# A change to a kernel

A Trainium2 kernel in raw Bass for eight cores. Each change is traced through the code before it is run; then its result is given, and at the end why.

## The inputs

From the reference program:

~~~python
kernel_name = 'mk_sandwich_d1_jaxref_2048_f50f7f'
~~~

The reference program's inputs, by name, type and shape, before any split over the cores:

~~~text
L0_attn_x: float32 [4, 4096, 2048]
L0_attn_wq: float32 [2048, 2048]
L0_attn_wk: float32 [2048, 2048]
L0_attn_wv: float32 [2048, 2048]
L0_attn_wo: float32 [2048, 2048]
L0_attn_fq1_w: float32 [128, 128]
L0_attn_fq1_b: float32 [128]
L0_attn_fq2_w: float32 [128, 128]
L0_attn_fq2_b: float32 [128]
L0_attn_fk1_w: float32 [128, 128]
L0_attn_fk1_b: float32 [128]
L0_attn_fk2_w: float32 [128, 128]
L0_attn_fk2_b: float32 [128]
L0_attn_norm_w: float32 [128]
L0_ffn_pweight: float32 [2048, 2048, 4]
L0_ffn_nweight: float32 [2048, 2048, 4]
L0_ffn_exps: float32 [4]
L0_ffn_bexps: float32 [4]
L0_ffn_mask_weight: float32 [4]
L0_ffn_scale: float32 [1]
L0_ffn_pbias: float32 [2048, 4]
L0_ffn_nbias: float32 [2048, 4]
L0_ffn_biasscale: float32 [1]
~~~

## The kernel

This version passes the check below. Parts that the changes do not touch are left out, as marked.

~~~python
import contextlib
import numpy as np
import ml_dtypes
import concourse.bass as bass
import concourse.mybir as mybir
from concourse.bass_utils import run_bass_kernel_spmd
F32 = mybir.dt.float32
BF16 = mybir.dt.bfloat16
AF = mybir.ActivationFunctionType
OP = mybir.AluOpType
AX = mybir.AxisListType
D = 2048
# ... lines 13 to 15 left out
TB = 4
NIC = 16
# ... lines 18 to 24 left out
T3_AT = {8: 0, 9: 1, 10: 2, 11: 3}
# ... lines 26 to 29 left out
PT_AT = {3: 0, 5: 1, 7: 2, 9: 3}
# ... lines 31 to 75 left out
def ring_plan():
# ... lines 77 to 88 left out
    def stage(name, t, fb):
        if name == "f":
            plan.append(("b", fb, False))
        for ic in range(16):
            plan.append((name, fb * 16 + ic, False))
    for f in range(NFS):
        t, h = f // H, f % H
        g, tb = v_part(f + 64)
# ... lines 97 to 126 left out
def build():
# ... lines 128 to 130 left out
    xo_d = din("xo", [2048, D])
    xp_d = din("xp", [2048, D])
# ... lines 133 to 143 left out
    out_d = nc.dram_tensor("out", [2048, D], F32, kind="ExternalOutput").ap()
    sc_w = {n: nc.dram_tensor("sc_w" + n, [64, 128, 1024], BF16, kind="Internal").ap()
            for n in "kqvof"}
    sc_bias = nc.dram_tensor("sc_bias", [2, D], BF16, kind="Internal").ap()
    sc_x2 = nc.dram_tensor("sc_x2", [2048, D], F32, kind="Internal").ap()
    trimask_d = nc.inline_tensor(np.triu(np.ones((128, 128))).astype(
        ml_dtypes.bfloat16), name="trimask").ap()
    with contextlib.ExitStack() as stack:
        def sbuf(name, shape, dt=F32):
            return stack.enter_context(nc.sbuf_tensor(name, shape, dt))
        def sem(name):
            return stack.enter_context(nc.semaphore(name))
        ln_h = [sbuf("ln_h0", [128, NIC * TILE], BF16), sbuf("ln_h1", [128, NIC * TILE], BF16)]
        ln_l = [sbuf("ln_l0", [128, NIC * TILE], BF16), sbuf("ln_l1", [128, NIC * TILE], BF16)]
        obuf = sbuf("obuf", [128, TB * D])
        abuf = sbuf("abuf", [128, TB * D])
        xs = sbuf("xs", [128, D])
# ... lines 161 to 170 left out
        on = sbuf("on", [128, 512])
# ... lines 172 to 196 left out
        xh = sbuf("xh", [128, D], BF16)
# ... lines 198 to 200 left out
        o_h = obuf[:, 0:4096].bitcast(BF16)
        o_l = obuf[:, 4096:8192].bitcast(BF16)
        xr = [xs[:], vb[:, 0:4096].bitcast(F32), vb[:, 4096:8192].bitcast(F32), st_f[:]]
        def turned(n):
            if n < 4:
                return ln_h[n % 2], ln_l[n % 2], ENDS["k", 16 * n - 17] if n >= 2 else 0
            if n in (4, 5):
                return ln_h[n % 2], ln_l[n % 2], ENDS["k", 16 * n - 17]
            if n in (6, 8, 10):
                t = (n - 6) // 2
                return ln_h[t % 2], ln_l[t % 2], ENDS["q", 64 + 16 * t + 15]
            if n in (7, 9):
                t = (n - 7) // 2
                return ln_h[t % 2], ln_l[t % 2], ENDS["f", t, 3, 0]
            return o_h, o_l, ENDS["o", 3, 3, 0]
        def row4(tb):
            return slice(tb * D, (tb + 1) * D)
        def result_of(name, n, tb):
# ... lines 219 to 221 left out
            return abuf[:, row4(tb)]
# ... lines 223 to 225 left out
        bkp = sc_f
        bpr, bnr, bex = xs[:, 0:64], xs[:, 64:128], xs[:, 128:132]
        b16, b16a, sgn, cnt = (xs[:, 160 + 16 * i:176 + 16 * i] for i in range(4))
        b16hl = [xs[:, 240 + 8 * i:248 + 8 * i].bitcast(BF16) for i in range(2)]
        outb = abuf[:, 6144:7168].bitcast(BF16), abuf[:, 6144:8192].bitcast(BF16)
        def acc_of(j):
            return on[:] if j < JOBS_AT[64, 0][0] else abuf[:, 7168:7680]
        PK = stack.enter_context(nc.psum_tensor("pk", [128, 512], F32))
        PQ = stack.enter_context(nc.psum_tensor("pq", [128, 512], F32))
        PV = stack.enter_context(nc.psum_tensor("pv", [128, 512], F32))
        PF = [stack.enter_context(nc.psum_tensor(f"pf{i}", [128, 512], F32)) for i in range(2)]
        PX = stack.enter_context(nc.psum_tensor("px", [128, 512], F32))
        PO = stack.enter_context(nc.psum_tensor("po", [128, 512], F32))
        PS = stack.enter_context(nc.psum_tensor("ps", [128, 512], F32))
        VP = (PV, PQ, PO, PS)
        WB = ((PK, PS, PX, PO), (PF[0], PF[1], PQ, PV))
        EA, EB = (PQ, PV, PF[0], PK), (PF[1], PX, PS, PO)
        END_BANKS = ((PS, PK, PQ, PV), (PK, PQ, PV, PF[0]), (PK, PF[1], PX, PS),
                     EA, EB, EA, EB, EA) + ((PF[1], PX), (PS, PO)) * 4
        x0h = [vb[:, tb * D:(tb + 1) * D] for tb in range(4)]
        ld_c = sem("ld_c")
        ld_x0 = [sem(f"ld_first{i}") for i in range(4)]
        ld_b = sem("ld_b")
        ld_x = [sem(f"ld_x{i}") for i in range(2)]
        ld_xs = sem("ld_xs")
        ld_xr = [sem(f"ld_xr{i}") for i in range(4)]
# ... lines 252 to 258 stand in the diff
        st_bg = sem("st_bg")
        st_bias = sem("st_bias")
        st_x2 = [sem(f"st_x2_{i}") for i in range(4)]
        st_out = sem("st_out")
        fm_sc = sem("fm_sc")
        fm_hi = sem("fm_hi")
        fm_lo = sem("fm_lo")
        co_sig = sem("co_sig")
        bi_clip = sem("bi_clip")
        bi_act = sem("bi_act")
        bi_val = sem("bi_val")
        ones_ok = sem("ones_ok")
        rg_use = sem("rg_use")
        rg_hi = sem("rg_hi")
        rg_lo = sem("rg_lo")
        bg_sig = sem("bg_sig")
        bg_free = sem("bg_free")
        bg_acc = sem("bg_acc")
        bg_hi = sem("bg_hi")
        bg_lo = sem("bg_lo")
        ln_var = sem("ln_var")
        ln_sd = sem("ln_sd")
        ln_x = sem("ln_x")
        ln_hi = sem("ln_hi")
        ln_lo = sem("ln_lo")
# ... lines 284 to 319 left out
        def stage(u):
            return abuf[:, (u % 3) * 2048:(u % 3 + 1) * 2048]
        def job_stage(u):
            buf = STAGING[u][0]
            return stage(buf) if buf < 3 else obuf[:, (buf - 1) * 2048:buf * 2048]
# ... lines 325 to 332 left out
        def _(sync):
            for tb in range(4):
                sync.dma_start(obuf[:, tb * D:(tb + 1) * D],
                               xp_d[tb * 128:(tb + 1) * 128, :]).then_inc(ld_x0[tb], 16)
            u = 0
            for n, (name, pid, own) in enumerate(PLAN):
# ... lines 339 to 345 left out
                        u += 1
                    continue
                sync.wait_ge(rg_use, n - R + 1)
                if n < len(SELF_BEFORE) + R:
                    sync.wait_ge(st_r[n % R], 16 * kept(n))
                m = STORED.get((name, pid), 0)
                if name in "kv" and n < ENDS["k", 32]:
                    sync.wait_ge(st_r[m % R], 16 * kept(m))
                if name == "q" and n < ENDS["q", 64]:
                    sync.wait_ge(st_bg, 16 * (1 + max(j for j, x in enumerate(JOBS)
                                                      if x[0] == "q")))
                if name == "b":
                    if n < ENDS["f", 0, 0, 0]:
                        sync.wait_ge(st_bias, 32)
                    sync.dma_start(piece(n)[0:2, 0:512], sc_bias[:, pid * 512:(pid + 1) * 512]
                                   ).then_inc(ld_r[n % R], 16)
                    continue
                if name in "of" and n < ENDS[name, 0, 0, 0]:
                    sync.wait_ge(st_bg, 16 * len(JOBS))
                sync.dma_start(piece(n), sc_w[name][pid]).then_inc(ld_r[n % R], 16)
            sync.wait_ge(st_out, 16 * 16)
            for tb in range(4):
                sync.wait_ge(st_x2[tb], 16 * 3)
        @block.gpsimd
        def _(gpsimd):
# ... lines 371 to 377 stand in the diff
                kind, i = JOBS[j]
                for k in range(loads_of(j)):
                    u = LOAD0[j] + k
                    buf, before, _ = STAGING[u]
                    if before >= 0:
                        gpsimd.wait_ge(bg_free, before + 1)
# ... lines 384 to 390 stand in the diff
                    else:
                        gpsimd.dma_start(job_stage(u).rearrange("p (j o) -> p j o", j=4),
                                         w_d[kind][4 * i:4 * i + 4].rearrange("j p o -> p j o")
                                         ).then_inc(ld_bg[buf], 16)
            def store_job(j):
                kind, i = JOBS[j]
                gpsimd.wait_ge(bg_lo, j + 1)
                if kind == "f":
                    gpsimd.dma_start(sc_w["f"][i], outb[0][:, 0:1024]).then_inc(st_bg, 16)
                else:
                    gpsimd.dma_start(
                        sc_w[kind][4 * i:4 * i + 4].rearrange("j p c -> p j c"),
                        outb[1].rearrange("p (j c) -> p j c", j=4)).then_inc(st_bg, 16)
            def load_xs(src, t, tb):
                row = t * TILE + tb * 128
                gpsimd.dma_start(xs[:], src[row:row + 128, :]).then_inc(ld_xs, 16)
            n_self = 0
            def store_pieces(first, last):
                nonlocal n_self
                for n in range(first, last):
                    name, pid, own = PLAN[n]
                    if own:
                        n_self += 1
                        gpsimd.wait_ge(rg_lo, n_self)
                        gpsimd.dma_start(sc_w[name][pid], piece(n)).then_inc(st_r[n % R], 16)
            for dst, src in ((bpr, pbias_d), (bnr, nbias_d), (bex, bexps_d)):
                gpsimd.dma_start(dst, src).then_inc(ld_b, 16)
            load_job(0)
            for s in range(-3, 64):
                t, h = s // H, s % H
                if s < 16:
                    store_pieces(ENDS["vp", s] - 4, ENDS["vp", s])
                if 0 <= s < 16:
                    store_pieces(ENDS["k", s] - 4, ENDS["k", s])
                if s >= 0 and h == 1:
                    load_ahead(t + 1, 0)
                    load_ahead(t + 1, 1)
                if s >= 0 and h in (5, 7):
                    load_ahead(t + 1, h // 2)
                for j in JOBS_AT.get((s, 0), []):
                    if j + 1 < len(JOBS):
                        load_job(j + 1)
                    store_job(j)
                if s == 16:
                    gpsimd.wait_ge(bi_val, 1)
                    for hl in range(2):
                        gpsimd.dma_start(sc_bias[hl].rearrange("(p j) -> p j", j=16),
                                         b16hl[hl]).then_inc(st_bias, 16)
            gpsimd.wait_ge(st_bias, 32)
            n_ln = 20
            for f in range(NFS):
                t, h = f // H, f % H
# ... lines 443 to 449 stand in the diff
                        n = 4 * (t - 1) + tb
                        gpsimd.wait_ge(x2_ok, n + 1)
                        row = (t - 1) * TILE + tb * 128
                        gpsimd.dma_start(sc_x2[row:row + 128, :],
                                         abuf[:, tb * D:(tb + 1) * D]).then_inc(st_x2[tb], 16)
                        if tb < 3:
                            load_xs(xo_d, t - 1, tb + 1)
                    if 1 <= t <= 2 and hs == 11:
                        gpsimd.wait_ge(st_x2[0], 16 * t)
                        load_xs(sc_x2, t - 1, 0)
                    if 1 <= t <= 2 and hs in N4_AT:
                        tb = N4_AT[hs]
                        n = 4 * (t - 1) + tb
                        gpsimd.wait_ge(y_ok, n + 1)
                        row = (t - 1) * TILE + tb * 128
                        gpsimd.dma_start(out_d[row:row + 128, :],
                                         abuf[:, tb * D:(tb + 1) * D]).then_inc(st_out, 16)
                        if tb < 3:
                            gpsimd.wait_ge(st_x2[tb + 1], 16 * t)
                            load_xs(sc_x2, t - 1, tb + 1)
                    if t >= 1 and hs in T3_AT:
                        n_ln += 1
                    if t < 3 and hs == 15:
                        load_xs(xo_d, t + 1, 0)
# ... lines 474 to 480 stand in the diff
                            if j + 1 < len(JOBS):
                                load_job(j + 1)
                            store_job(j)
            for tb in range(4):
                if tb in (1, 2):
                    gpsimd.wait_ge(o_mm, (0, 60, 64)[tb])
                if tb == 3:
                    gpsimd.wait_ge(sta, 128)
                row = 3 * TILE + tb * 128
                gpsimd.dma_start(xr[tb], xo_d[row:row + 128, :]).then_inc(ld_xr[tb], 16)
# ... lines 491 to 497 stand in the diff
                for tb in range(4):
                    gpsimd.wait_ge(y_ok, 4 * n + tb + 1)
                    row = n * TILE + tb * 128
                    gpsimd.dma_start(out_d[row:row + 128, :], result_of("f", n, tb)
                                     ).then_inc(st_out, 16)
        @block.tensor
        def _(tensor):
            rn = 0
            n_map = 0
            n_kv = 0
            copied = 0
            def mm3(out, lT_hi, lT_lo, r_hi, r_lo, start, stop):
                tensor.matmul(out, lT_hi, r_hi, start=start, stop=False)
                tensor.matmul(out, lT_hi, r_lo, start=False, stop=False)
                return tensor.matmul(out, lT_lo, r_hi, start=False, stop=stop)
            def take(name, pid):
                nonlocal rn
                n = rn
                rn += 1
                assert PLAN[n][0:2] == (name, pid)
                if SELF[n]:
                    tensor.wait_ge(rg_lo, self_count(n + 1))
                else:
                    tensor.wait_ge(ld_r[n % R], 16 * landed(n))
                return piece(n)
            def ln_of(t):
                return ln_h[t % 2], ln_l[t % 2]
            def values_part(s):
                g, q = v_part(s)
                lh, ll = ln_of(g // 4)
# ... lines 528 to 534 stand in the diff
                    for tb in range(4):
                        at = slice(ic * TILE + tb * 128, ic * TILE + (tb + 1) * 128)
                        e = mm3(VP[tb][:], lh[:, at], ll[:, at], w[:, 0:512], w[:, 512:1024],
                                ic == 0, ic == 15)
                    e.then_inc(rg_use, 1)
            def projection(bank, w, j, lh, ll):
                for i in range(4):
                    ic = 4 * j + i
                    at = slice(ic * TILE, (ic + 1) * TILE)
                    e = mm3(bank[:], w[:, i * 256:i * 256 + 128], w[:, i * 256 + 128:i * 256 + 256],
                            lh[:, at], ll[:, at], ic == 0, ic == 15)
                e.then_inc(rg_use, 1)
            def map_early(g):
                nonlocal n_map
                tensor.wait_ge(ks_lo, g + 1)
                tensor.wait_ge(fm_x, n_map)
                for c in range(4):
                    at = slice(c * 128, (c + 1) * 128)
                    e = mm3(PF[c // 2][:, (c % 2) * 256:(c % 2 + 1) * 256],
                            k_h[:, at], k_l[:, at], fmw_h[:, 256:512], fmw_l[:, 256:512],
                            c % 2 == 0, c % 2 == 1)
                e.then_inc(fm_mm, 1)
                n_map += 1
            def state_early(g):
                nonlocal n_kv
                vg = g // 4
                tensor.wait_ge(kts_lo, g + 1)
                tensor.wait_ge(vp_lo, 4 * (vg + 1))
                tensor.wait_ge(sta, g)
                vh, vl = vb_h[vg % 2], vb_l[vg % 2]
# ... lines 565 to 593 left out
            def stage_matmuls(name, n, fb, tbs, banks):
                nonlocal copied
                ah, al = (o_h, o_l) if name == "o" or n == 3 else ln_of(n)
                if name == "f":
                    bias = take("b", fb)[0:2, 0:512]
                    for i in range(len(tbs)):
                        e = tensor.matmul(banks[i][:], ones2[:], bias, start=True, stop=False)
                    e.then_inc(rg_use, 1)
                for ic in range(16):
                    w = take(name, fb * 16 + ic)
                    if name == "o" and fb == 0 and ic in (0, 15):
                        tensor.wait_ge(ld_o[ic % 2], 32 * (8 * n + 8))
                    for i, tb in enumerate(tbs):
                        at = slice(ic * TILE + tb * 128, ic * TILE + (tb + 1) * 128)
                        e = mm3(banks[i][:], ah[:, at], al[:, at], w[:, 0:512],
                                w[:, 512:1024], ic == 0 and name == "o", ic == 15)
                    e.then_inc(rg_use, 1)
                copied += len(tbs)
            def stages(f):
                for (name, n, fb, tbs) in STAGES_AT.get(f, []):
                    if fb == 0:
                        tensor.wait_ge(ks_lo, 65 + f)
                        tensor.wait_ge(sc_m, f - 1)
                        tensor.wait_ge(sta, n_kv)
                        tensor.wait_ge(o_n, f - 1)
                    elif fb == 1:
                        tensor.wait_ge(fm_x, n_map)
                        tensor.wait_ge(qs_lo, 1 + f)
                        tensor.wait_ge(vf_lo, f)
# ... lines 623 to 629 stand in the diff
                if f == 0:
                    state_early(63)
                if 1 <= f <= NFS:
                    tensor.wait_ge(qs_lo, f)
                    feature_map(1, q_h, q_l)
                if 2 <= f <= NFS + 1:
                    i = f - 2
                    g = 64 + i
                    vh, vl = vb_h[g // 4 % 2], vb_l[g // 4 % 2]
                    tensor.wait_ge(sc_lo, i + 1)
                    tensor.wait_ge(sts_lo, i + 1)
                    tensor.wait_ge(o_n, i)
                    for j in range(4):
                        at = slice(j * 128, (j + 1) * 128)
                        col = slice(j * 512 + (g % 4) * 128, j * 512 + (g % 4 + 1) * 128)
                        mm3(PO[:, at], qp_h[:, at], qp_l[:, at], sc_h[:, at], sc_l[:, at],
                            j == 0, False)
                        e = mm3(PO[:, at], sm_h[:, at], sm_l[:, at], vh[:, col], vl[:, col],
                                False, j == 3)
                    e.then_inc(o_mm, 1)
            def rest(f):
                nonlocal n_kv
                if f < NFS:
                    tensor.wait_ge(ks_lo, 64 + f + 1)
                    feature_map(0, k_h, k_l)
                if 1 <= f <= NFS:
                    i = f - 1
                    g = 64 + i
                    vg = g // 4
# ... lines 659 to 671 left out
                    tensor.wait_ge(sta, 64 + i)
                    if vg > 16:
                        tensor.wait_ge(vf_lo, 4 * (vg - 16))
                    vh, vl = vb_h[vg % 2], vb_l[vg % 2]
                    for j in range(4):
                        at = slice(j * 128, (j + 1) * 128)
                        col = slice(j * 512 + (g % 4) * 128, j * 512 + (g % 4 + 1) * 128)
                        e = mm3(PX[:, at], kt_h[:, at], kt_l[:, at], vh[:, col], vl[:, col],
                                j == 0, j == 3)
                    e.then_inc(kv_mm, 1)
                    n_kv += 1
            for f in range(NFS):
                t, h = f // H, f % H
                vg, vtb = v_part(f + 64)
                has_v = 1 <= f <= 60
                lh, ll = ln_of(t)
                vlh, vll = ln_of(vg // 4)
                def values(ic):
                    w = take("v", (vg % 4) * 16 + ic)
                    at = slice(ic * TILE + vtb * 128, ic * TILE + (vtb + 1) * 128)
                    mm3(PV[:], vlh[:, at], vll[:, at], w[:, 0:512], w[:, 512:1024],
                        ic == 0, ic == 15).then_inc(rg_use, 1)
                tensor.wait_ge(ks_lo, 64 + f)
                if has_v:
                    if f == 1:
                        tensor.wait_ge(vp_lo, 68)
# ... lines 698 to 704 stand in the diff
                        values(2 * j)
                        values(2 * j + 1)
                middle(f)
                if f == 0:
                    tensor.wait_ge(vp_lo, 68)
                tensor.wait_ge(qs_lo, f)
                for j in range(4):
                    if has_v:
                        values(8 + 2 * j)
                        values(9 + 2 * j)
                    projection(PQ, take("q", h * 4 + j), j, lh, ll)
                stages(f)
                if copied > 0:
                    tensor.wait_ge(wt_ev, copied)
                rest(f)
            e_banks = iter(zip(END_STAGES, END_BANKS))
            def next_stage():
                (name, n, fb, tbs), banks = next(e_banks)
                stage_matmuls(name, n, fb, tbs, banks)
            middle(64)
            tensor.wait_ge(ks_lo, 128)
# ... lines 726 to 732 stand in the diff
            tensor.wait_ge(fm_x, n_map)
            next_stage()
            middle(65)
            tensor.wait_ge(wt_ev, COPIED["f", 2, 1, 0])
            tensor.wait_ge(sta, n_kv)
            tensor.wait_ge(sc_m, 64)
            next_stage()
            rest(65)
            tensor.wait_ge(wt_ev, COPIED["f", 2, 2, 0])
            next_stage()
            tensor.wait_ge(wt_ev, COPIED["f", 2, 2, 3])
            tensor.wait_ge(o_n, 64)
            next_stage()
            for fb in range(2):
                tensor.wait_ge(wt_ev, COPIED["o", 3, fb, 3])
                next_stage()
            tensor.wait_ge(wt_ev, COPIED["o", 3, 2, 3])
            next_stage()
            before = [COPIED["o", 3, 3, 3]] * 2 + [COPIED["f", 3, fb, pair + 1]
                                                   for pair in (0, 2) for fb in range(4)]
# ... lines 753 to 759 stand in the diff
            n_ln = 0
            n_turn = 0
            n_root = 0
            n_self = 0
            n_sig = 0
            for dst, src in ((trimask[:], trimask_d), (fmb[:], fb_d),
                             (kqf[:], fm_d), (bkp[:], pb_d), (nw_sb[:], normw_d),
                             (cc[:], coef_d)):
                scalar.dma_start(dst, src).then_inc(ld_c, 16)
            def root():
                nonlocal n_root
                n_root += 1
# ... lines 772 to 797 stand in the diff
                name = PLAN[n][0]
                src = stage(u)[:, (n_self % 4) * 512:(n_self % 4 + 1) * 512]
                if n_self % 4 == 0:
                    scalar.wait_ge(ld_st[u % 3], 16 * (u // 3 + 1))
                if n >= R:
                    scalar.wait_ge(rg_use, n - R + 1)
                    scalar.wait_ge(st_r[n % R], 16 * kept(n - R))
                if name == "k":
                    scalar.copy(piece(n).rearrange("p (i hl o) -> p i hl o", i=4, hl=2)[:, :, 0, :],
                                src.rearrange("p (i o) -> p i o", i=4)).then_inc(rg_hi, 1)
                else:
                    scalar.copy(piece(n)[:, 0:512], src).then_inc(rg_hi, 1)
                n_self += 1
            def job_start(j):
                nonlocal n_sig
                kind, i = JOBS[j]
                u = LOAD0[j]
                if kind == "f":
                    for k in range(2):
                        scalar.wait_ge(ld_bg[STAGING[u + k][0]], 16 * STAGING[u + k][2])
                        scalar.activation(job_stage(u + k), job_stage(u + k), AF.Sigmoid,
                                          bias=0.0, scale=1.0).then_inc(bg_sig, 1)
                    n_sig += 2
                    return
                scalar.wait_ge(ld_bg[STAGING[u][0]], 16 * STAGING[u][2])
                if j > 0:
                    scalar.wait_ge(st_bg, 16 * j)
                if kind == "q":
                    scalar.copy(outb[1].rearrange("p (g hl o) -> p g hl o", g=16, hl=2)[:, :, 0, :],
# ... lines 827 to 830 left out
                        job_stage(u).rearrange("p (g o) -> p g o", g=4), AF.Copy, bias=0.0,
                        scale=nw_sb[:, 0:1]).then_inc(bg_hi, 1)
            def job_finish(j):
                if JOBS[j][0] == "f":
                    nf = sum(1 for x in JOBS[:j + 1] if x[0] == "f")
                    scalar.wait_ge(bg_acc, nf)
                    scalar.wait_ge(st_bg, 16 * j)
                    scalar.copy(outb[0][:, 0:512], acc_of(j)).then_inc(bg_hi, 1)
            def jobs_at(s, half):
                js = JOBS_AT.get((s, half), [])
                for j in js:
                    job_start(j)
                    if j != js[-1]:
                        job_finish(j)
            def jobs_end(s, half):
                js = JOBS_AT.get((s, half), [])
                if js:
                    job_finish(js[-1])
            def map_first(i, q):
                scalar.wait_ge(fm_mm, i + 1)
                scalar.wait_ge(fm_x, i)
                scalar.activation(f1b[:], PF[0][:], AF.Identity, bias=fmb[:, 2 - 2 * q:3 - 2 * q],
                                  scale=1.0).then_inc(fm_b, 1)
            for tb in range(5):
                if tb < 4:
# ... lines 856 to 862 stand in the diff
            scalar.wait_ge(fm_sc, 1)
            scalar.copy(fmw_h[:], kqf[:]).then_inc(fm_hi, 1)
            for s in range(-3, NPS + 1):
                t, h = s // H, s % H
                g, q = v_part(s)
                if 0 <= s < 16:
# ... lines 869 to 875 stand in the diff
                        scalar.wait_ge(kv_mm, 4 * g - 4)
                    for tb in range(4):
                        scalar.copy(vb_h[g % 2][:, tb * 512:(tb + 1) * 512], VP[tb][:]
                                    ).then_inc(vp_hi, 1)
                if s >= 1:
                    scalar.wait_ge(fm_x, s)
                    if s >= 2:
                        scalar.wait_ge(kv_mm, s - 1)
                    scalar.copy(kt_h[:], kqf[:]).then_inc(kts_hi, 1)
                if s < 12:
                    for n in range(ENDS["vp", s + 1] - 4, ENDS["vp", s + 1]):
                        piece_high(n)
                if 0 <= s < NPS:
                    if s == 15:
                        scalar.activation(cc[:, 0:4], cc[:, 0:4], AF.Sigmoid, bias=0.0, scale=1.0
                                          ).then_inc(co_sig, 1)
                        scalar.wait_ge(bi_clip, 1)
                        scalar.activation(sgn, b16, AF.Sign, bias=0.0, scale=1.0)
                        scalar.activation(b16a, b16, AF.Abs, bias=0.0, scale=15.0
                                          ).then_inc(bi_act, 1)
                    jobs_at(s, 0)
                if 0 <= s < NPS:
                    scalar.wait_ge(rg_use, ENDS["k", s])
                    scalar.copy(k_h[:], PK[:]).then_inc(ks_hi, 1)
                    jobs_end(s, 0)
                    if h in P1_AT:
                        root()
                        norm_high(obuf[:, row4(P1_AT[h] % 2)])
            def token_roots(t, hs):
                if t >= 1 and hs in N2_AT:
                    root()
                if t >= 1 and hs in N3_AT:
                    root()
                    norm_high(abuf[:, row4(N3_AT[hs])])
                if 1 <= t <= 2 and hs in N4_AT:
                    root()
                if t < 3 and hs in N1_AT:
                    root()
# ... lines 914 to 922 stand in the diff
                    scalar.copy(result_of(name, n, tb)[:, fb * 512:(fb + 1) * 512],
                                banks[i][:]).then_inc(wt_ev, 1)
            def middle(f):
                if 1 <= f <= NFS:
                    i = f - 1
                    map_first(map_index(i, 1), 1)
                    scalar.wait_ge(fm_x, map_index(i, 1) + 1)
                if 2 <= f <= NFS + 1:
                    i = f - 2
                    scalar.wait_ge(o_mm, i + 1)
                    scalar.wait_ge(sc_lo, i + 1)
                    scalar.activation(on[:], PO[:], AF.Square, bias=0.0, scale=1.0
                                      ).then_inc(o_sq, 1)
                if 1 <= f <= NFS:
                    if f > 1:
                        scalar.wait_ge(o_mm, f - 1)
                    scalar.copy(qp_h[:], kqf[:]).then_inc(qps_hi, 1)
                if 2 <= f <= NFS + 1:
                    scalar.wait_ge(o_var, f - 1)
                    scalar.activation(gn_r[:], gn_r[:], AF.Sqrt, bias=0.0, scale=1.0
                                      ).then_inc(o_sd, 1)
            def rest(f):
                if 2 <= f <= NFS + 1:
                    scalar.wait_ge(o_n, f - 1)
                    if f > 2:
                        scalar.wait_ge(ld_o[(f - 3) % 2], 32 * ((f - 3) // 2 + 1))
                    scalar.copy(on_h[:], on[:]).then_inc(os_hi, 1)
                if f < NFS:
# ... lines 951 to 956 left out
                    scalar.copy(kp_h[:], kqf[:]).then_inc(kps_hi, 1)
                if 1 <= f <= NFS:
# ... lines 959 to 962 left out
                    scalar.copy(sc_h[:], sc_f[:]).then_inc(sts_hi, 1)
                    scalar.wait_ge(sc_m, i + 1)
                    scalar.copy(sm_h[:], on[:]).then_inc(sc_hi, 1)
                if f < NFS:
                    scalar.wait_ge(kps_lo, f + 1)
                    scalar.wait_ge(kv_mm, 64 + f)
                    for dst, src in ((kt_h, kp_h), (kt_l, kp_l)):
                        scalar.dma_start_transpose(dst.rearrange("p (j d) -> p j d", j=4), src[:]
                                                   ).then_inc(ld_kt, 16)
                if 2 <= f <= NFS + 1:
# ... lines 973 to 975 left out
                    for dst, src in ((o_h, on_h), (o_l, on_l)):
                        scalar.dma_start_transpose(
                            dst[:, at].rearrange("p (j c) -> p j c", j=4), src[:]
                        ).then_inc(ld_o[i % 2], 16)
            for f in range(NFS):
                t, h = f // H, f % H
                vg, vtb = v_part(f + 64)
# ... lines 983 to 986 left out
                scalar.wait_ge(rg_use, ENDS["k", 64 + f] - (2 if 1 <= f <= 60 else 0))
                scalar.copy(k_h[:], PK[:]).then_inc(ks_hi, 1)
# ... lines 989 to 995 left out
                if 1 <= f <= 60:
                    scalar.wait_ge(rg_use, ENDS["vf", f] - 1)
                    i = 4 * vg - 5 - 64
                    if i >= 0:
                        scalar.wait_ge(o_mm, i + 1)
                    else:
                        scalar.wait_ge(kv_mm, 4 * vg - 4)
                    scalar.copy(vb_h[vg % 2][:, vtb * 512:(vtb + 1) * 512], PV[:]
                                ).then_inc(vf_hi, 1)
                scalar.wait_ge(rg_use, ENDS["q", 64 + f])
                scalar.copy(q_h[:], PQ[:]).then_inc(qs_hi, 1)
                if f < 16:
                    jobs_end(64 + f, 1)
                for (name, n, fb, tbs) in STAGES_AT.get(f, []):
                    if name == "o" and fb == 0:
                        if n == 0:
                            scalar.wait_ge(st_bg, 16 * len(JOBS))
                        else:
                            scalar.wait_ge(st_out, 64 * n)
                    copies(name, n, fb, tbs, WB[fb % 2])
                rest(f)
            middle(64)
            copies(*END_STAGES[0], END_BANKS[0])
            rest(64)
            copies(*END_STAGES[1], END_BANKS[1])
            middle(65)
            copies(*END_STAGES[2], END_BANKS[2])
            rest(65)
            for k in range(3, 7):
                copies(*END_STAGES[k], END_BANKS[k])
            for tb in range(5):
# ... lines 1027 to 1033 stand in the diff
            copies(*END_STAGES[7], END_BANKS[7])
            for _ in range(4):
                root()
            for k in range(8, 16):
                copies(*END_STAGES[k], END_BANKS[k])
                if k in (11, 15):
                    root()
                    root()
        @block.vector
        def _(vector):
            n_ln = 0
            n_root = 0
            n_self = 0
            n_sig = 0
            n_xs = 0
            vector.memset(st_f[:], 0.0)
            vector.memset(ones2[:], 1.0)
            vector.drain().then_inc(ones_ok, 1)
            def low(dst, bank, hi):
                return vector.scalar_tensor_tensor(dst, bank, 1.0, hi, OP.mult, OP.subtract)
            def statistics(src):
                nonlocal n_root
                n_root += 1
                for j in range(4):
                    vector.bn_stats(mv[:, j * 6:(j + 1) * 6], src[:, j * 512:(j + 1) * 512])
                vector.drain()
# ... lines 1060 to 1066 left out
            def normalise(blk):
                return vector.tensor_scalar(blk, blk, stat[:, 0:1], rstd[:, 0:1],
                                            OP.subtract, OP.mult)
            def norm_low(blk, hi):
                nonlocal n_ln
                n_ln += 1
                vector.wait_ge(ln_hi, n_ln)
                vector.tensor_tensor(blk.bitcast(BF16)[:, 0:D], blk, hi, OP.subtract
                                     ).then_inc(ln_lo, 1)
            def piece_low(n):
                nonlocal n_self
                src = stage(n_self // 4)[:, (n_self % 4) * 512:(n_self % 4 + 1) * 512]
                n_self += 1
                vector.wait_ge(rg_hi, n_self)
                if PLAN[n][0] == "k":
                    p4 = piece(n).rearrange("p (i hl o) -> p i hl o", i=4, hl=2)
                    vector.tensor_tensor(p4[:, :, 1, :], src.rearrange("p (i o) -> p i o", i=4),
                                         p4[:, :, 0, :], OP.subtract).then_inc(rg_lo, 1)
                else:
                    vector.tensor_tensor(piece(n)[:, 512:1024], src, piece(n)[:, 0:512],
                                         OP.subtract).then_inc(rg_lo, 1)
            def job_start(j):
# ... lines 1089 to 1091 left out
                if kind == "f":
                    acc = acc_of(j)
                    vector.drain()
                    for k in range(2):
                        n_sig += 1
                        vector.wait_ge(bg_sig, n_sig)
                        for n in range(4):
                            src = job_stage(u + k)[:, n * 512:(n + 1) * 512]
                            if k == 0 and n == 0:
                                vector.tensor_scalar(acc, src, cc[:, 0:1], None, OP.mult)
                            else:
                                vector.scalar_tensor_tensor(
                                    acc, src, (cc, ncc)[k][:, n:n + 1], acc, OP.mult, OP.add)
# ... lines 1105 to 1171 left out
            for tb in range(5):
                if tb < 4:
                    blk = obuf[:, tb * D:(tb + 1) * D]
                    vector.wait_ge(ld_x0[tb], 16)
                    statistics(blk)
                    normalise(blk)
                    vector.drain().then_inc(ln_x, 1)
                if tb > 0:
                    norm_low(obuf[:, row4(tb - 1)], x0h[tb - 1])
# ... lines 1181 to 1194 left out
            for s in range(-3, NPS + 1):
# ... lines 1196 to 1200 left out
                if 0 <= s < NPS and h in PT_AT:
                    norm_low(obuf[:, row4(PT_AT[h] % 2)], xh[:])
# ... lines 1203 to 1228 left out
                if 0 <= s < NPS:
# ... lines 1230 to 1234 left out
                    if h in P1_AT:
                        tb = P1_AT[h]
                        blk = obuf[:, (tb % 2) * D:(tb % 2 + 1) * D]
                        vector.wait_ge(ld_x[tb % 2], 16 * (2 * t + tb // 2 + 1))
                        statistics(blk)
                        normalise(blk)
# ... lines 1241 to 1261 left out
            def add_norm(name, n, tb, other, dst):
                blk = result_of(name, n, tb)
                finish_statistics(mv_of(name, n, tb))
                normalise(blk)
                vector.drain()
                return vector.tensor_tensor(dst, other, blk, OP.add)
            def token_norms(t, hs):
                if t >= 1 and hs in N2_AT:
                    tb = N2_AT[hs]
                    next_xs()
                    add_norm("o", t - 1, tb, xs[:], abuf[:, row4(tb)])
                    vector.drain().then_inc(x2_ok, 1)
                if t >= 1 and hs in N3_AT:
                    tb = N3_AT[hs]
                    blk = abuf[:, row4(tb)]
                    statistics(blk)
                    vector.wait_ge(st_x2[tb], 16 * t)
                    normalise(blk)
                    vector.drain().then_inc(ln_x, 1)
                if 1 <= t <= 2 and hs in N4_AT:
                    tb = N4_AT[hs]
                    next_xs()
                    add_norm("f", t - 1, tb, xs[:], abuf[:, row4(tb)])
                    vector.drain().then_inc(y_ok, 1)
                if t < 3 and hs in N1_AT:
                    next_xs()
                    statistics(xs)
                    normalise(xs[:])
                    vector.drain().then_inc(ln_x, 1)
            def window(t, hs):
                if t >= 1 and hs in T3_AT:
                    norm_low(abuf[:, row4(T3_AT[hs])], xh[:])
                if t < 3 and hs in T1_AT:
                    norm_low(xs[:], xh[:])
# ... lines 1296 to 1369 left out
            for f in range(NFS):
                t, h = f // H, f % H
                vg, vtb = v_part(f + 64)
# ... lines 1373 to 1385 left out
                if 1 <= f <= 60:
                    at = slice(vtb * 512, (vtb + 1) * 512)
                    vector.wait_ge(vf_hi, f)
                    low(vb_l[vg % 2][:, at], PV[:], vb_h[vg % 2][:, at]).then_inc(vf_lo, 1)
# ... lines 1390 to 1405 left out
            for tb in range(4):
                blk = abuf[:, row4(tb)]
                vector.wait_ge(ld_xr[tb], 16)
                add_norm("o", 3, tb, xr[tb], blk)
                vector.drain().then_inc(x2_ok, 1)
                if tb > 0:
                    norm_low(xr[tb - 1], xh[:])
                statistics(blk)
                vector.tensor_scalar(xr[tb], blk, stat[:, 0:1], rstd[:, 0:1],
                                     OP.subtract, OP.mult)
                vector.drain().then_inc(ln_x, 1)
            norm_low(xr[3], xh[:])
            gather(*END_STAGES[7])
            for tb in range(4):
                vector.wait_ge(ld_xr[tb], 32)
                add_norm("f", 2, tb, xr[tb], result_of("f", 2, tb))
                vector.drain().then_inc(y_ok, 1)
            for k in range(8, 16):
                gather(*END_STAGES[k])
                if k in (11, 15):
                    for tb in END_STAGES[k][3]:
                        add_norm("f", 3, tb, abuf[:, row4(tb)], result_of("f", 3, tb))
# ... lines 1428 to 1438 left out
def kernel(**inputs):
# ... lines 1440 to 1442 left out
    zeros = np.zeros((2048, D), np.float32)
# ... lines 1444 to 1473 left out
    out = np.empty((4, 4096, D), np.float32)
# ... lines 1475 to 1478 left out
~~~

## The check

Each version is built for the chip and then run in the instruction-level simulator with its race detector on. The run must end, and the outputs must be finite and agree with the reference within bounds. A version can fail by a data race, a semaphore race, a deadlock, NaN or inf, wrong values, a read of memory that it has not written, or a refusal by the build. The simulator fills memory that was never written with NaN and refuses most reads of bytes that still belong to an earlier tile.

## Change 1, to the kernel above

~~~diff
--- before.py
+++ after.py
@@ -252,7 +252,8 @@
         ld_st = [sem(f"ld_st{i}") for i in range(3)]
         ld_r = [sem(f"ld_r{i}") for i in range(R)]
         ld_bg = [sem(f"ld_bg{i}") for i in range(5)]
-        ld_ln = sem("ld_ln")
+        ld_lnh = sem("ld_lnh")
+        ld_lnl = sem("ld_lnl")
         ld_kt = sem("ld_kt")
         ld_o = [sem(f"ld_o{i}") for i in range(2)]
         st_r = [sem(f"st_r{i}") for i in range(R)]
@@ -371,7 +372,7 @@
             def load_ahead(t, tb):
                 src = xp_d if t < 4 else xo_d
                 row = (t % 4) * TILE + tb * 128
-                gpsimd.wait_ge(ld_ln, 32 * max(4, 4 * (t - 1) + 3 + tb))
+                gpsimd.wait_ge(ld_lnl, 16 * max(4, 4 * (t - 1) + 3 + tb))
                 gpsimd.dma_start(obuf[:, (tb % 2) * D:(tb % 2 + 1) * D],
                                  src[row:row + 128, :]).then_inc(ld_x[tb % 2], 16)
             def load_job(j):
@@ -384,7 +385,7 @@
                     elif buf < 3:
                         gpsimd.wait_ge(rg_lo, 128)
                     else:
-                        gpsimd.wait_ge(ld_ln, 32 * 4)
+                        gpsimd.wait_ge(ld_lnl, 16 * 4)
                     if kind == "f":
                         gpsimd.dma_start(job_stage(u), (pw_d, nw_d)[k][i]
                                          ).then_inc(ld_bg[buf], 16)
@@ -443,7 +444,7 @@
                 for half in range(2):
                     hs = 2 * h + half
                     if t >= 1 and hs == 5:
-                        gpsimd.wait_ge(ld_ln, 32 * n_ln)
+                        gpsimd.wait_ge(ld_lnl, 16 * n_ln)
                         load_xs(xo_d, t - 1, 0)
                     if t >= 1 and hs in N2_AT:
                         tb = N2_AT[hs]
@@ -474,7 +475,7 @@
                     if t < 3 and hs in T1_AT:
                         n_ln += 1
                         if T1_AT[hs] < 3:
-                            gpsimd.wait_ge(ld_ln, 32 * n_ln)
+                            gpsimd.wait_ge(ld_lnl, 16 * n_ln)
                             load_xs(xo_d, t + 1, T1_AT[hs] + 1)
                     if f < 16:
                         for j in JOBS_AT.get((64 + f, half), []):
@@ -491,7 +492,7 @@
             for tb in range(4):
                 gpsimd.wait_ge(x2_ok, 13 + tb)
                 gpsimd.wait_ge(st_x2[tb], 16 * 3)
-                gpsimd.wait_ge(ld_ln, 32 * (45 + tb))
+                gpsimd.wait_ge(ld_lnl, 16 * (45 + tb))
                 row = 2 * TILE + tb * 128
                 gpsimd.dma_start(xr[tb], sc_x2[row:row + 128, :]).then_inc(ld_xr[tb], 16)
             for n in range(2, 4):
@@ -528,7 +529,8 @@
                 if q == 0:
                     tensor.wait_ge(vp_lo, 4 * g)
                 if q == 0 and g % 4 == 0:
-                    tensor.wait_ge(ld_ln, 32 * 4 * (g // 4 + 1))
+                    tensor.wait_ge(ld_lnh, 16 * 4 * (g // 4 + 1))
+                    tensor.wait_ge(ld_lnl, 16 * 4 * (g // 4 + 1))
                 for j in range(4):
                     ic = 4 * q + j
                     w = take("v", (g % 4) * 16 + ic)
@@ -623,7 +625,8 @@
                     else:
                         tensor.wait_ge(wt_ev, COPIED[name, n, fb - 2, 3])
                     if name == "f" and fb == 0:
-                        tensor.wait_ge(ld_ln, 32 * (28 + 8 * n))
+                        tensor.wait_ge(ld_lnh, 16 * (28 + 8 * n))
+                        tensor.wait_ge(ld_lnl, 16 * (28 + 8 * n))
                         tensor.wait_ge(ones_ok, 1)
                     stage_matmuls(name, n, fb, tbs, WB[fb % 2])
             def middle(f):
@@ -698,7 +701,8 @@
                     else:
                         tensor.wait_ge(vf_lo, f - 1)
                     if vg % 4 == 0 and vtb == 0:
-                        tensor.wait_ge(ld_ln, 32 * (20, 24, 32, 40)[vg // 4 - 4])
+                        tensor.wait_ge(ld_lnh, 16 * (20, 24, 32, 40)[vg // 4 - 4])
+                        tensor.wait_ge(ld_lnl, 16 * (20, 24, 32, 40)[vg // 4 - 4])
                 for j in range(4):
                     projection(PK, take("k", h * 4 + j), j, lh, ll)
                     if has_v:
@@ -726,7 +730,8 @@
             tensor.wait_ge(qs_lo, 64)
             tensor.wait_ge(vf_lo, 60)
             tensor.wait_ge(sc_m, 63)
-            tensor.wait_ge(ld_ln, 32 * 44)
+            tensor.wait_ge(ld_lnh, 16 * 44)
+            tensor.wait_ge(ld_lnl, 16 * 44)
             next_stage()
             rest(64)
             tensor.wait_ge(wt_ev, COPIED["f", 2, 0, 3])
@@ -753,7 +758,8 @@
             for k in range(8):
                 tensor.wait_ge(wt_ev, before[k])
                 if k % 4 == 0:
-                    tensor.wait_ge(ld_ln, 32 * (46 + k // 2))
+                    tensor.wait_ge(ld_lnh, 16 * (46 + k // 2))
+                    tensor.wait_ge(ld_lnl, 16 * (46 + k // 2))
                 next_stage()
         @block.scalar
         def _(scalar):
@@ -772,26 +778,29 @@
                 scalar.wait_ge(ln_var, n_root)
                 scalar.activation(rstd[:], rstd[:], AF.Sqrt, bias=0.0, scale=1.0
                                   ).then_inc(ln_sd, 1)
+            def turned_part(n, tb, l):
+                used = turned(n)[2]
+                if used > 0:
+                    scalar.wait_ge(rg_use, used)
+                return turned(n)[l].rearrange("p (ic c) -> p ic c", ic=NIC)[
+                    :, :, tb * 128:(tb + 1) * 128]
             def norm_high(blk):
                 nonlocal n_ln
                 n_ln += 1
+                src = x0h[n_ln - 1] if n_ln <= 4 else xh[:]
                 scalar.wait_ge(ln_x, n_ln)
                 if n_ln > 4:
-                    scalar.wait_ge(ld_ln, 32 * (n_ln - 1))
-                scalar.copy(x0h[n_ln - 1] if n_ln <= 4 else xh[:], blk).then_inc(ln_hi, 1)
-            def turn(blk):
+                    scalar.wait_ge(ld_lnh, 16 * (n_ln - 1))
+                scalar.copy(src, blk).then_inc(ln_hi, 1)
+                dst = turned_part((n_ln - 1) // 4, (n_ln - 1) % 4, 0)
+                scalar.wait_ge(ln_hi, n_ln)
+                scalar.dma_start_transpose(dst, src).then_inc(ld_lnh, 16)
+            def turn_low(blk):
                 nonlocal n_turn
-                n, tb = n_turn // 4, n_turn % 4
                 n_turn += 1
-                dst_h, dst_l, used = turned(n)
+                dst = turned_part((n_turn - 1) // 4, (n_turn - 1) % 4, 1)
                 scalar.wait_ge(ln_lo, n_turn)
-                if used > 0:
-                    scalar.wait_ge(rg_use, used)
-                hi = x0h[tb] if n == 0 else xh[:]
-                for dst, src in ((dst_h, hi), (dst_l, blk.bitcast(BF16)[:, 0:D])):
-                    scalar.dma_start_transpose(
-                        dst.rearrange("p (ic c) -> p ic c", ic=NIC)[:, :, tb * 128:(tb + 1) * 128],
-                        src).then_inc(ld_ln, 16)
+                scalar.dma_start_transpose(dst, blk.bitcast(BF16)[:, 0:D]).then_inc(ld_lnl, 16)
             def piece_high(n):
                 nonlocal n_self
                 u = n_self // 4
@@ -856,7 +865,7 @@
                     root()
                     norm_high(obuf[:, row4(tb)])
                 if tb > 0:
-                    turn(obuf[:, row4(tb - 1)])
+                    turn_low(obuf[:, row4(tb - 1)])
             own = [n for n in range(len(SELF_BEFORE) - 1) if SELF[n]]
             for n in own[0:4]:
                 piece_high(n)
@@ -869,7 +878,7 @@
                     for n in range(ENDS["k", s] - 4, ENDS["k", s]):
                         piece_high(n)
                 if 0 <= s < NPS and h in PT_AT:
-                    turn(obuf[:, row4(PT_AT[h] % 2)])
+                    turn_low(obuf[:, row4(PT_AT[h] % 2)])
                 if q == 3:
                     scalar.wait_ge(rg_use, ENDS["vp", s])
                     if g >= 2:
@@ -914,9 +923,9 @@
                     norm_high(xs[:])
             def window(t, hs):
                 if t >= 1 and hs in T3_AT:
-                    turn(abuf[:, row4(T3_AT[hs])])
+                    turn_low(abuf[:, row4(T3_AT[hs])])
                 if t < 3 and hs in T1_AT:
-                    turn(xs[:])
+                    turn_low(xs[:])
             def copies(name, n, fb, tbs, banks):
                 scalar.wait_ge(rg_use, ENDS[name, n, fb, tbs[0]])
                 for i, tb in enumerate(tbs):
@@ -1027,7 +1036,7 @@
                 if tb < 4:
                     root()
                 if tb > 0:
-                    turn(xr[tb - 1])
+                    turn_low(xr[tb - 1])
                 if tb < 4:
                     root()
                     norm_high(xr[tb])
~~~

### Trace

1. The hunks in the diff's order.
   - `ld_ln` becomes two semaphores, `ld_lnh` and `ld_lnl`.
   - gpsimd `load_ahead`, `load_job`, the hs==5 load, the `T1_AT` load and the tail `xr` loads now wait on `ld_lnl` at 16 per block.
   - tensor (`values_part`, `stages`, main v, both tail waits) waits on both, each at 16 per block.
   - scalar gains `turned_part`. `norm_high` now waits on `ld_lnh` only and issues the high transpose itself. `turn` becomes `turn_low`, which issues only the low transpose.
   - The four call sites are renamed. Buffers touched: `xh`, `x0h`, `ln_h`, `ln_l`, `o_h`, `o_l`, `obuf`, `xs`, `abuf`, `xr`.

2. Constants. Before, each block added 32 to `ld_ln`; now it adds 16 to each semaphore. `32 * 4 * (g // 4 + 1)` maps to 16·4·(g//4+1) on both, and 28+8n, (20,24,32,40), 44 and 46+k//2 map likewise. Each threshold is the same block count.

3. Does the earlier `rg_use` wait make a cycle? It now stands in `norm_high`, before that block's `turn_low`.
   - Chunk n=2..4 waits for `ENDS["k", 16n-17]`, the last k step of the previous group. The scalar engine already passed `rg_use` for it at its `ks_hi` copy.
   - n=5 wants k 63, also past. n=6, 8, 10 want q of f=15, 31, 47, passed at the `qs_hi` copies of the previous period.
   - n=7 and 9 want `ENDS["f", t, 3, 0]`. The xs load for them is issued at hs 15, after the loads that serve the f-norms of the same period in the single `xs`, and those norms need the f stages. The exact `N1_AT` and `STAGES_AT` tables are left out, but the printed order points to no cycle.
   - n=11 wants `ENDS["o", 3, 3, 0]`. The tail's `before` begins with `COPIED["o", 3, 3, 3]` for the banks of stage 6, so o block 3 is stage 6, and the scalar engine runs `copies` for k=3..6 before that loop.

4. Can `norm_high(n)` overwrite `xh` while the vector engine's `norm_low(n-1)` still reads it? The wait is now only `ld_lnh, 16 * (n_ln - 1)`, which does not cover `norm_low`. In the old code `norm_high(n)` for n>4 waited for `32 * (n_ln - 1)`, met only by a `turn(n-1)` issued earlier in the same scalar stream. So the call `turn_low(n-1)` still comes before `norm_high(n)`, and `scalar.wait_ge(ln_lo, n_turn)` closes it. In the first loop, where `norm_high(tb)` precedes `turn_low(tb-1)`, the sources are four separate `x0h` blocks.

5. Is the high transpose's source written in time? `scalar.copy(src, blk).then_inc(ln_hi, 1)` is followed by `scalar.wait_ge(ln_hi, n_ln)` and then the transpose, so the copy has completed. Both transposes issue from ACT, the same stream, so the Trainium skill's warning on two transposing streams is not triggered.

6. `ld_lnh` increments. For n>4, transpose n is issued after `ld_lnh >= 16(n-1)`, so one is in flight at a time. The first four may overlap, but the first wait is 64, their full sum. No partial count can satisfy a wait.

7. `ld_lnl` increments. Which wait keeps low n behind low n-1? `turn_low` has only `rg_use` and `ln_lo`. In the old code `norm_high(n)` waited for `32 * (n_ln - 1)`, covering low n-1 as well; that wait is gone. What remains is the reload of the source block.
   - For `xs` blocks, the next load waits `16 * n_ln`, so low n is complete before block n+1 arrives: ordered.
   - For `obuf` blocks, `load_ahead(t, tb)` waits 16·max(4, 4(t-1)+3+tb). For t=1 this is 64, 64, 80, 96 for blocks 5, 6, 7, 8.

8. By hand, s=1 to 7.
   - gpsimd at h=1 loads blocks 5 and 6, both after 64. They go to separate blocks of `obuf`.
   - scalar `turn_low` for `PT_AT` 3 issues low 5 (64 to 80), and at h=5 issues low 6 (80 to 96).
   - Low 6 requires `ln_lo` 6, hence `ln_hi` 6, `ln_x` 6 and load 6, gated at 64. `norm_high(6)` adds `ld_lnh >= 80`, which says high 5 landed. None of these implies low 5 landed.
   - gpsimd at h=5 runs `load_ahead(1, 2)` with `gpsimd.wait_ge(ld_lnl, 80)`, then overwrites the `obuf` block from which low 5 reads.

9. Could queue order save it? Low 5 and low 6 are both on ACT. The Trainium skill's DMA page says completion is not FIFO per issuing engine, and that two DMAs in flight on one semaphore let a wait pass before the earlier has fully landed. So 80 can be reached by part of low 5 plus part of low 6, with low 5 still reading block 5.

10. Could another wait order low 6 after the gpsimd wait at 80? Scalar waits fed by gpsimd at this point are `st_r` and `ld_bg`. The printed `piece_high` waits on `st_r[n % R]` for an older piece, whose store precedes the h=5 load in gpsimd order. At s=5 gpsimd issues its piece stores before `load_ahead`, so those waits do not pass through the wait at 80. Tensor's next wait on `ld_lnl` is at a chunk total, 128. The `JOBS_AT` and `kept` tables are left out, but no printed wait gives the order.

11. Repetition. The wait at 96 for block 8 stands against lows 6 and 7 in the same way: low 7's load was released at 80, not at 96. The same holds in the other prologue groups. The tail lows on `xr[0..3]` also have four sources and no wait on `ld_lnl` between them, while gpsimd waits for 45, 46, 47, 48 times 16, so low 46 can feed the wait for 45.

12. Weighing. Thresholds, buffer order in `xh`, and the moved `rg_use` waits hold. The lost serialisation of the low transposes leaves waits on `ld_lnl` that different DMAs' increments can meet. This is a matter of ordering, present on every schedule from s=5 on, and the semaphore itself shows it. The overwrite of `obuf` behind it is the consequence, a possible data race. The forecast is a semaphore race on `ld_lnl`.

Verdict before the run: it fails with a semaphore race (chance of passing: 8 in 100).

### Result

The version failed with a semaphore race.

~~~text
SemaphoreRace: Activation (I-37594) increments semaphore 130:ld_lnl from 80 to 96 and is not ordered after Pool (I-5409)'s wait for it >= 80, which can be met by Activation (I-37512) (incremented it to 80) and also by this update: on hardware the wait may pass after either.
~~~

## Trying a fix

Steps 7 to 9 found this: the scalar increment of `ld_lnl` from 80 to 96 is low 6, and Pool's wait for 80 is `load_ahead(1, 2)`. The repair tried here orders each later low behind its predecessor. A wait in `turn_low` also mends step 11's places.

~~~diff
--- before.py
+++ after.py
@@ -801,4 +801,6 @@
                 dst = turned_part((n_turn - 1) // 4, (n_turn - 1) % 4, 1)
                 scalar.wait_ge(ln_lo, n_turn)
+                if n_turn > 4:
+                    scalar.wait_ge(ld_lnl, 16 * (n_turn - 1))
                 scalar.dma_start_transpose(dst, blk.bitcast(BF16)[:, 0:D]).then_inc(ld_lnl, 16)
             def piece_high(n):
~~~

From low 5 on, every low is issued after all earlier lows have landed, so its increments follow those that any wait counted. The first four may overlap, since no wait asks for less than 64. The new wait concerns only transposes issued earlier by the same engine, so it adds no cycle. `norm_high` still waits only on `ld_lnh`. The remaining risk is the earlier `rg_use` waits, which depend on left-out tables and have not yet run that far. Chance of passing: 90 in 100.

The patched version passed the check.

The run confirms the wait in `turn_low`; the patched version was not run on a chip. It cures the fault and gives up the overlap of a low transpose with the one before it, from low 5 on. The forecast's "`norm_high` still waits only on `ld_lnh`" is too narrow: it also waits on `ln_x`, on `ln_hi` and, through `turned_part`, on `rg_use`. Of the two transpose semaphores, `ld_lnh` is the only one.

## Why change 1 failed

The rule of a wait for at least a count: an increment that the wait did not count is safe when it is ordered after the wait, or after the increments that the wait counted. Before the change the second case held. `norm_high` waited for `32 * (n_ln - 1)`, so from block 5 on both transposes of a block had landed before the next block's were issued. The added wait gives that order back to the low transposes alone. On a chip the Trainium skill's DMA page lets such a wait pass before the earlier DMA has fully landed; Pool could then reload the `obuf` block that low 5 still reads (not run).

The trace in hindsight. The forecast was right. Steps 7 to 9 decided it. One count is false: step 1's "four call sites" are five calls of `turn`, in four hunks, which does not touch the argument. Steps 1 and 4 also word the waits of `norm_high` too narrowly, as `ld_lnh` only. Step 10's list, "`st_r` and `ld_bg`", leaves out `scalar.wait_ge(st_bg, 16 * j)`, also fed by Pool; which jobs run by then is left out, and the message settles that nothing gives the order. Step 3 rests partly on the left-out `N1_AT` and `STAGES_AT`; the patched version keeps the moved `rg_use` waits and passed, which settles its doubt about a cycle. Step 11's tail and its wait at 96 are the same fault, not run separately; the patch covers both (low 46 then waits for 720).

To carry over. When one DMA semaphore is split in two, check for each half, at every wait on it, that each increment the wait does not count is ordered after the wait or after the increments it counts; a wait kept on one half need not give that order to the other.
